# A change to a kernel

A Trainium2 kernel in raw Bass. Each change is traced through the code before it is run; then its result is given, and at the end why.

## The inputs

From the reference program:

~~~python
kernel_name = 'mk_gnn_ffn_d1_gnn_r8_0ffe34'
~~~

The reference program's inputs, by name, type and shape:

~~~text
x: float32 [6250, 256]
src: int32 [100000]
dst: int32 [100000]
L0_gnn_W: float32 [256, 256]
L0_gnn_att_src: float32 [8, 32]
L0_gnn_att_dst: float32 [8, 32]
L0_gnn_bias: float32 [256]
L0_gnn_ln_scale: float32 [256]
L0_gnn_ln_bias: float32 [256]
L0_ffn_W_gat: float32 [256, 16]
L0_ffn_att_src: float32 [4, 4]
L0_ffn_att_dst: float32 [4, 4]
L0_ffn_b_gat: float32 [16]
L0_ffn_ln_gamma: float32 [16]
L0_ffn_ln_beta: float32 [16]
L0_ffn_W1: float32 [4, 256, 512]
L0_ffn_b1: float32 [4, 512]
L0_ffn_W2: float32 [4, 512, 256]
L0_ffn_b2: float32 [4, 256]
L0_ffn_edge_index: int32 [2, 131072]
~~~

## The kernel

This version passes the check below. Parts that the changes do not touch are left out, as marked.

~~~python
import concourse.bass as bass
from concourse import mybir
from contextlib import ExitStack
N = 6250
T = 49
NP = T * 128
D = 256
BLK = 128
CH = 4
NSL = 4
CG = 8
RUN = 7
RING = 6
HB = 512
HC = 344
HW = HC + 50
LAST = N - 1 - 48 * 128
ONE = 2.0 ** 124 * 1024 / 1052
SPREAD = 16.0
PRE2 = 8
LATE = 3
class Tick:
    def __init__(self, sem):
        self.sem, self.n = sem, 0
    def one(self):
        self.n += 1
        return self.sem, 1
    def now(self):
        return self.sem, self.n
class Graph:
    pass
def build(nc, x_d, src_d, dst_d, W_d, as_d, ad_d, bias_d, lns_d, lnb_d, Wg_d, gas_d, gad_d, bg_d, gam_d, bet_d,
# ... lines 33 to 35 left out
    ALU = mybir.AluOpType
    ACT = mybir.ActivationFunctionType
    X = mybir.AxisListType.X
    ctx = ExitStack()
    with ctx:
        def sb(name, shape, dt=f32):
            return ctx.enter_context(nc.sbuf_tensor(name, shape, dt))
        def pb(name, shape, dt=f32):
            return ctx.enter_context(nc.psum_tensor(name, shape, dt))
        def sem(name):
            return ctx.enter_context(nc.semaphore(name))
        def sems(names):
            return [sem(n) for n in names.split()]
# ... lines 49 to 52 left out
        for q in (g1, g2):
# ... lines 54 to 61 left out
            q.table = nc.dram_tensor(f"table{q.n}", (NP, q.P), f32).ap()
            q.asrc = nc.dram_tensor(f"asrc{q.n}", (NP, q.H), f32).ap()
            q.tm_d = nc.dram_tensor(f"tm{q.n}", (2 * q.K * 128,), i16).ap()
# ... lines 65 to 77 left out
        def runs_of(i):
            return range(0 if i == 0 else (CG * i - 1) // RUN + 1, (CG * i + CG - 1) // RUN + 1)
        ROUNDS = NC2 // W2
# ... lines 81 to 85 left out
        Y_d = nc.dram_tensor("Y", (25, 4, 128, 2 * D), f32).ap()
# ... lines 87 to 106 left out
        iota = sb("iota", [128, 128])
        ident = sb("ident", [128, 128])
        ident16 = sb("ident16", [128, 128], b16)
        tri = sb("tri", [128, 128])
        ones = sb("ones", [128, 128])
        pidx = sb("pidx", [128, 9])
        rmask = sb("rmask", [128, 1])
# ... lines 114 to 132 left out
        DR = Sall[:, 2048:3072].bitcast(f16).rearrange("p (s n) -> p s n", s=2)
# ... lines 134 to 143 left out
        dlT_d = nc.dram_tensor("dlT1", (NC1, 128), f16).ap()
# ... lines 145 to 159 left out
        pbank = [pb(f"pb{i}", [128, 512]) for i in range(8)]
        sbank = [pbank[2], pbank[3], pbank[4]]
        z1b, z1c = (z.rearrange("p s c h -> p (s c h)").rearrange("p (s c h) -> p s c h", s=2, c=CG) for z in (zb, zc))
        def tmp(i, dt, n=1024):
            ap = big[:, i * 1024:i * 1024 + n]
            return ap.bitcast(dt) if dt != f32 else ap
        def xtmp(i, dt, n=1024):
            ap = x_f[:, i * 1024:i * 1024 + n]
            return ap.bitcast(dt) if dt != f32 else ap
# ... lines 169 to 176 left out
        FIRST, MORE, LAG = 4, 4, 9
        xgroups = [(0, FIRST), (FIRST, 10), (10, 20), (20, 34), (34, T)]
        XEND = [hi - 1 for _, hi in xgroups]
        def stats_by(i):
            return min(FIRST + MORE * (i + 1), T)
        ROOT_AT, FACTOR_AT = [2, 5, 9, 16, 25], [0, 2, 5, 9, 13]
        NB = 8
# ... lines 184 to 199 left out
        CT = [x_f[:, 7680 + 64 * n:7744 + 64 * n].bitcast(f16) for n in range(2)]
# ... lines 201 to 212 left out
        def turn_at(k):
            return 5 * k + 2
        def column(j):
            return j // HB * HB + j % 16 * (HB // 16) + j % HB // 16
        def hot_at(g):
            return 5 * (g // 4) + g % 4 + 3
# ... lines 219 to 228 left out
        dlT2_d = nc.dram_tensor("dlT2", (K2 * 128, 128), f16).ap()
# ... lines 230 to 235 left out
        NYB = len(Yb)
# ... lines 237 to 245 left out
        NW, NY = len(whole), len(whole) + len(pieces) // 3
        def Y_at(n, ei):
            if ei == 3:
                return xT[:, 2 * n:2 * n + 2, 0:D]
            k = n % NY
            z = whole[k][:, 512 * ei:512 * ei + 512] if k < NW else pieces[3 * (k - NW) + ei]
            return z.rearrange("p (t d) -> p t d", t=2)
        def wait_y(e, n):
            k = n % NY
            e.wait_ge(v_y, len(downs))
            e.wait_ge(l_y2[k], (16 if k < NW else 48) * (n // NY + 1) + y_base[k])
# ... lines 257 to 274 left out
        def outs(n):
            return min(8 * (n + 1 - len([k for k in pe_pairs if k <= n])), 4 * (T - len(pe_tiles)))
        def wait_read(e, n):
            if n in pe_pairs:
                e.wait_ge(p_dn, len(downs) + pe_tiles.index((n, 1)) + 1)
            else:
                e.wait_ge(v_out, outs(n))
# ... lines 282 to 290 left out
        l_g = sems("l_g0 l_g1 l_g2 l_g3")
        l_d1, s_dlT, v_oT, p_tp, a_w32, p_ad, v_z, a_ex, v_msg, p_sum, v_add = sems(
            "l_d1 s_dlT v_oT p_tp a_w32 p_ad v_z a_ex v_msg p_sum v_add")
        l_dr = sems("l_dr0 l_dr1")
        s_bF, v_mk, p_mk, s_dg, p_tot2, s_tm2, s_tails, s_base, p_ps, v_pk = sems(
# ... lines 296 to 302 left out
        s_self, a_self, s_start2, p_last = sems("s_self a_self s_start2 p_last")
        names2 = "v_st v_oh a_tw p_ad v_z a_ex v_ms p_sm v_wh v_ad"
        main2 = dict(zip(names2.split(), sems(" ".join(n + "2" for n in names2.split()))))
        main2["l_g"], main2["l_dr"] = sems("l_gg0 l_gg1 l_gg2"), sems("l_dq0 l_dq1")
# ... lines 307 to 319 left out
        left_d = nc.dram_tensor("left2", (128, J2), i16).ap()
# ... lines 321 to 358 left out
        LATE_FOLD = 34
        LEFT_AT = next(n for n, ops in enumerate(sort_slots) if ("left",) in ops) // CG
        def sort_at(n):
            return sort_slots[n] if n < len(sort_slots) else []
        def ffn_order():
            def up(bi):
                for f in range(4):
                    if groups[blk[bi][1]][1] == 4:
                        yield [("up", bi, f, 0)]
                        yield [("up", bi, f, 1)]
                    else:
                        yield [("up", bi, f, 0), ("up", bi, f, 1)]
            def down(bi):
                for j in range(groups[blk[bi][1]][1]):
                    yield [("down", bi, j)]
            yield from up(0)
            for bi in range(len(blk)):
                ups, dns = list(up(bi + 1)) if bi + 1 < len(blk) else [], list(down(bi))
                while ups or dns:
                    yield from ups[0:2] + dns[0:1]
                    ups, dns = ups[2:], dns[1:]
                if blk[bi][1] == 12 and blk[bi][0] + 2 < 4:
                    yield [("weights", blk[bi][0] + 2)]
        ffn_steps = list(ffn_order())
# ... lines 383 to 385 left out
        def ffn_at(n):
            return [op for s in ffn_steps[taken[n]:taken[n + 1]] for op in s] if n >= 0 else []
# ... lines 388 to 421 left out
        def sp_rows2(sp, m, n, base):
            r = n - 2 * base
            if r >= 2:
                sp.wait_ge(m["v_st"], r - 1)
            sp.dma_start(DR2[:, n % 2, :], dlT2_d[8 * n:8 * n + 8, :].rearrange("c n -> (c n)").partition_broadcast(128)).then_inc(
                m["l_dr"][n % 2], 16)
        def sp_edges2(sp, m, lo, hi, base, fill):
# ... lines 429 to 431 left out
            for i in range(lo, hi + 2):
                for u in range(4):
                    if u in (1, 2) and i + 1 < hi:
                        sp_rows2(sp, m, 2 * i + 1 + u, base)
                    for k in range(CH):
# ... lines 437 to 440 left out
        def sp_runs(sp, buf, ap, done):
            for lo, hi in ((0, 96), (96, FULL1)):
                sp.dma_start(buf[lo:hi, :], ap[lo * 896:hi * 896].rearrange("(p j) -> p j", j=896)).then_inc(done, 16)
            sp.dma_start(buf[FULL1:FULL1 + 1, 0:g1.E - 896 * FULL1], ap[896 * FULL1:g1.E].rearrange("(p j) -> p j", p=1)).then_inc(done, 16)
        def sp_far_peaks(sp):
            reg = sp.alloc_register("sp_farp")
            sp.wait_ge(s_flag, 2)
            sp.load([reg], flags[0:1, 1:2])
            with sp.If_ne(reg, 0):
                sp.wait_ge(s_farp, 1)
                sp_runs(sp, farD, dst_d, l_farp)
                sp_runs(sp, farS, src_d, l_farp)
            sp.free_register(reg)
        def sp_far(sp):
            reg = sp.alloc_register("sp_far")
            sp.load([reg], flags[0:1, 0:1])
            with sp.If_ne(reg, 0):
                sp.wait_ge(s_far, 1)
                sp_runs(sp, lastD, dst_d, l_far)
                sp_runs(sp, lastS, src_d, l_far)
                sp.dma_start(x_sb, g1.table.rearrange("(t p) r -> p t r", p=128)[:, :, 0:D]).then_inc(l_far, 16)
                sp.wait_ge(s_far, 2)
            sp.free_register(reg)
        def sync_program(sp):
# ... lines 465 to 479 left out
            for i in range(T):
                sp.wait_ge(a_hc, i + 1)
                sp.dma_start(g1.table[128 * i:128 * i + 128, :], hrow[i % 4]).then_inc(l_h[i % 4], 16)
                if i % 2 == 0 and i < 12:
                    t0 = 24 + 2 * i
                    sp.dma_start(x_sb[:, t0:t0 + 4, :], xv[:, t0:t0 + 4, :]).then_inc(x_first[t0 // 12 * 12][0], 16)
# ... lines 486 to 550 left out
            def yload(n):
                k = 1 if n == 24 else 2
                if n >= NY:
                    wait_read(sp, n - NY)
                if n % NY < NW:
                    sp.dma_start(whole[n % NY].rearrange("p (e c) -> p e c", e=3)[:, :, 0:k * D],
                                 Y_d[n, 0:3, :, 0:k * D].rearrange("e p c -> p e c")).then_inc(l_y2[n % NY], 16)
                else:
                    for ei in range(3):
                        sp.dma_start(pieces[3 * (n % NY - NW) + ei][:, 0:k * D], Y_d[n, ei, :, 0:k * D]).then_inc(l_y2[n % NY], 16)
# ... lines 561 to 580 left out
        def sp_true_peaks(sp, q, flagged, ready):
            reg = sp.alloc_register(f"sp_peak{q.n}")
            sp.wait_ge(s_flag, flagged)
            sp.load([reg], flags[0:1, q.n:q.n + 1])
            with sp.If_ne(reg, 0):
                sp.wait_ge(s_ready, ready)
                sp.dma_start(q.asrc.rearrange("(t p) h -> p t h", p=128), asall[:, :, 0:q.H]).then_inc(l_ta[q.n - 1], 16)
            sp.free_register(reg)
# ... lines 589 to 601 left out
        def g_edges2(g, m, lo, hi, base):
            for i in range(lo, hi):
                s, r = i % 3, i - base
                if m is main2 and i == 2:
                    g_true_peaks(g, g2, 3, 2)
                    g.wait_ge(s_tab, 2)
# ... lines 608 to 610 left out
                for k in range(W2):
                    c = i * W2 + k
                    if r >= 4 and k and k % 4 == 0:
                        g.wait_ge(m["p_sm"], W2 * (r - 4) + 7 + k)
                    g.indirect_dma_start(out=Gt2[s][:, k, :], out_offset=None, in_=g2.table,
                                         in_offset=bass.IndirectOffsetOnAxis(ap=g2.idx[:, c:c + 1], axis=0)).then_inc(m["l_g"][s], 16)
        def pool_program(g):
# ... lines 618 to 620 left out
            g.iota(iota16[:, :], [[1, 1136]], base=0, channel_multiplier=0, **imp).then_inc(s_c, 1)
            g.memset(ones[:, :], 1.0).then_inc(s_c, 1)
            g.memset(epsc[:, :], 1e-5).then_inc(s_c, 1)
            g.memset(ones16[:, :], 1.0).then_inc(s_c, 1)
            g.wait_ge(s_c, 6)
            for out, op in ((ident, ALU.is_equal), (tri, ALU.is_gt), (ident16, ALU.is_equal)):
                g.affine_select(out=out[:, :], in_=ones[:, :], compare_op=op, fill=0.0, base=0, pattern=[[1, 128]],
                                channel_multiplier=-1).then_inc(s_c, 1)
            g.affine_select(out=rmask[:, :], in_=ones[:, 0:1], compare_op=ALU.is_gt, fill=0.0, base=N - 48 * 128,
                            pattern=[[0, 1]], channel_multiplier=-1).then_inc(s_c, 1)
            gb = Tick(s_b3)
            g.wait_ge(l_w, 16 * 10)
            for out, row in ((bias3, biasB), (lnb3, lnbB)):
                rest = row
                for n in range(3):
                    g.tensor_copy(b3part, rest).then_inc(*gb.one())
                    g.wait_ge(*gb.now())
                    g.tensor_scalar(out if n == 0 else b3row, b3part, ident[:, n:n + 1], None, ALU.mult).then_inc(*gb.one())
                    if n < 2:
                        g.tensor_tensor(b3rest, rest, b3part, ALU.subtract).then_inc(*gb.one())
# ... lines 641 to 653 left out
            for i in range(NG1):
                for k in range(CG):
                    c = i * CG + k
                    if i >= 4 and k % 2 == 0:
                        g.wait_ge(p_sum, (i - 4) * CG + k + 2)
                    g.indirect_dma_start(out=G1[i % 4][:, k, :], out_offset=None, in_=g1.table,
# ... lines 660 to 713 left out
        def a_sort(a, op):
            if op[0] == "turn":
                k = op[1]
                a.wait_ge(p_hot, turn_at(k))
                a.copy(CT[k % 2], hot_bank[:, 0:128]).then_inc(a_av, 1)
            if op[0] == "hot":
                g = op[1]
                a.wait_ge(p_hot, hot_at(g))
                if g >= 4:
                    a.wait_ge(p_pl, 4 * (g - 3))
                a.activation(Av[g % 4], hot_bank[:, :], ACT.Relu).then_inc(a_av, 1)
        def a_ffn(a, op):
            if op[0] == "up" and op[3] == 1:
                _, bi, f, _ = op
                ei, gi = blk[bi]
                n, nt, b = 4 * bi + f, groups[gi][1], 5 + (4 * bi + f) % 2
                a.wait_ge(p_up, n + 1)
                if bi >= 2:
                    a.wait_ge(p_dn, last_down[bi - 2] + 1)
                a.activation(hh[:, bi % 2, f, 0:nt * 128], pbank[b][:, 0:nt * 128], ACT.Gelu,
                             bias=b1c[:, ei, f:f + 1]).then_inc(a_gel, 1)
        def a_edges2(a, m, lo, hi, base, fill, tag):
            regs = [a.alloc_register(f"acr{tag}_{k}") for k in range(W2)]
            nf = 0
            def tables(i, u):
                r = i - base
                a.load(regs[u * CH:u * CH + CH], g2.tm[0:1, i * W2 + u * CH:i * W2 + u * CH + CH])
                if u == 0 and r >= 2:
                    a.wait_ge(m["p_ad"], 4 * (r - 2) + 4)
                for k in range(u * CH, u * CH + CH):
                    t = a.copy(tabw[:, i % 2, 24 * k:24 * k + 24],
                               tab3f[:, bass.ds(a.snap(regs[k], min_val=0, max_val=T * 24), 24)])
                t.then_inc(m["a_tw"], 1)
            for u in range(4):
                tables(lo, u)
            for i in range(lo, hi + 2):
                for u in range(4):
                    for k in range(CH):
                        if u == 1 and k == 2 and lo <= i - 1 < hi:
                            r = i - 1 - base
                            a.wait_ge(m["v_z"], 4 * r + 4)
                            a.activation(Gt2[(i - 1) % 3][:, :, 16:20], z2[(i - 1) % 2], ACT.Exp).then_inc(m["a_ex"], 1)
                        if k == 0 and i + 1 < hi:
                            tables(i + 1, u)
                        if fill:
# ... lines 759 to 789 left out
        def scalar_program(a):
            a.wait_ge(s_c, 10)
            def deviations(k):
                lo, hi = xgroups[k]
                a.wait_ge(s_mv, k + 1)
                a.activation(rs1[:, lo:hi], mv1[:, lo:hi, 1], ACT.Sqrt, bias=epsc[:, :]).then_inc(a_rs, 1)
# ... lines 796 to 806 left out
            for lo, hi in ((5120, 6144), (9984, 11592), (11592, 13200)):
                a.activation(big[:, lo:hi], ones[:, 0:1].broadcast_to([128, hi - lo]), ACT.Copy, scale=0.0).then_inc(a_rs, 1)
            reg = a.alloc_register("a_run")
            def first_halves(i):
                for n in runs_of(i):
                    a.load([reg], g1.tm[0:1, 128 * K1 + n:128 * K1 + n + 1])
                    if n >= RING:
                        a.wait_ge(p_ad, (RUN * (n - RING) + RUN - 1) // CG + 1)
                    o = a.snap(reg, min_val=0, max_val=(T - 1) * 48)
                    a.activation(tabr[n % RING], tab31f[:, bass.ds(o, 48)], ACT.Copy, scale=maskA[:, n:n + 1]).then_inc(a_tabA, 1)
                    a.activation(tabs[n % RING], tab31f[:, bass.ds(o + 48, 48)], ACT.Copy, scale=maskB[:, n:n + 1]).then_inc(a_tabA, 1)
# ... lines 818 to 820 left out
            for i in range(NG1 + 1):
# ... lines 822 to 827 left out
                for k in range(CG):
                    if k == 3 and i >= 1:
                        a.wait_ge(v_z, 4 * e + 4)
                        a.activation(G1[e % 4][:, :, 256:264], z1b[:, e % 2, :, :], ACT.Exp).then_inc(a_ex, 1)
                    if k == 4 and i + 1 < NG1:
                        first_halves(i + 1)
                    for op in sort_at(i * CG + k):
# ... lines 835 to 891 left out
            for kind, q in out_a:
                n, j = pe_tiles[q]
                if kind == "diag":
                    if q >= 2:
                        a.wait_ge(p_dn, len(downs) + q - 1)
                    for ei in range(4):
                        t = a.activation(diag[:, q % 2, ei, :], ident[:, :], ACT.Copy, scale=gate[:, 2 * n + j, ei:ei + 1])
                    t.then_inc(a_sc, 1)
                else:
# ... lines 901 to 912 left out
        GE = [7, 15, 23, 31, 39, 45, 48]
        LASTG = len(GE) - 1
        GL = [0] + [e + 1 for e in GE[:-1]]
        def group_of(i):
            return next(g for g, e in enumerate(GE) if i <= e)
        def mid_order():
# ... lines 919 to 921 left out
            for k in range(200):
# ... lines 923 to 966 left out
                ready3 = max([ready3] + [g for n, g in late3 if n == k])
                if x_next == T and all(x[0] < k for x in late):
                    return vo, ao, po, go
        B3 = 2 * (3 + 3 + 2 + 2)
        mid_v, mid_a, mid_p, mid_g = mid_order()
        v_at, a_at, p_at, g_at = ({op: n + 1 for n, op in enumerate(o)} for o in (mid_v, mid_a, mid_p, mid_g))
        def mid_A(i):
            return pbank[5 + i % 2][:, 0:256]
        def mid_B(i):
            return pbank[(7, 4)[i % 2]][:, 0:256]
        def mid_F(g):
            return pbank[2 + g % 2][:, 0:24 * (GE[g] - GL[g] + 1)].rearrange("p (t c) -> p t c", c=24)
        def p_features(pe, q, Wx, i, m):
            M = q.F + 2 * q.H
            if i < T:
# ... lines 982 to 985 left out
                for k in range(2):
                    t = pe.transpose(pbank[m % 2][:, k * 128:k * 128 + 128], x_sb[:, i, k * 128:k * 128 + 128], ident[:, :])
                t.then_inc(p_tr, 1)
            if 0 <= i - 2 < T:
# ... lines 990 to 998 left out
        def p_map_row(pe, q, made, value, banks):
            pe.wait_ge(made, value)
            for k in range(q.K):
                t = pe.matmul(pbank[banks[k // 4]][0:1, 128 * (k % 4):128 * (k % 4) + 128], tcn[:, k:k + 1], ident[:, :],
                              start=True, stop=True)
            t.then_inc(p_tm, 1)
        def p_peaks(pe, q, n):
            H = q.H
            pe.wait_ge(s_pk, 2 * n + 1)
            pe.transpose(pbank[4][0:2 * H, 0:128], small[:, 0:2 * H], ident[:, :]).then_inc(p_pk, 1)
            pe.wait_ge(s_pk, 2 * n + 2)
            pe.matmul(pbank[4][:, 128:128 + 2 * H], ones[0:2 * H, :], small[0:2 * H, 0:2 * H], start=True, stop=True).then_inc(p_pk, 1)
        def peak_views(q):
            H = q.H
            return (Sb[:, 0, 1, 0:1], Sb[:, 0, 1, 8:8 + H],
                    (x_f[:, 1024:] if q.n == 1 else early)[:, 0:q.NCH * H].rearrange("p (c h) -> p c h", h=H), Sb[:, 1, 0, :],
                    Sb[:, 2:4, :, :].rearrange("p s c n -> p (s c n)")[:, 0:H * 128].rearrange("p (h n) -> p h n", n=128))
        def p_true_peaks(pe, q, flagged, ready):
            H = q.H
# ... lines 1018 to 1021 left out
            with pe.If_ne(reg, 0):
                pe.wait_ge(s_ready, ready)
                with pe.Fori(0, q.NCH) as i:
                    pe.wait_ge(xs["v"], 5)
                    for h in range(H):
                        pe.transpose(pbank[h // 4][:, 128 * (h % 4):128 * (h % 4) + 128], ZH[:, h, :], ident[:, :]).then_inc(xs["p"], 1)
                    pe.wait_ge(xs["p"], H)
                    pe.sem_inc(xs["end_p"], 1)
# ... lines 1030 to 1034 left out
        def p_far_sources(pe, width):
            with pe.Fori(0, T) as t:
                pe.wait_ge(xo["v"], 3)
                pe.transpose(pbank[0][:, 0:128], farH, ident[:, :]).then_inc(xo["p"], 1)
                pe.wait_ge(xo["v"], 4)
                pe.matmul(pbank[1][:, 0:width], farHT, farTab[:, 0:width], start=True, stop=True).then_inc(xo["p"], 1)
                pe.wait_ge(xo["p"], 2)
                pe.sem_inc(xo["end_p"], 1)
                pe.wait_ge(xo["go_p"], 1)
                pe.sem_clear(xo["go_p"])
        def p_far_peaks(pe):
# ... lines 1046 to 1048 left out
            with pe.If_ne(reg, 0):
                with pe.Fori(0, 896) as j:
                    p_far_sources(pe, 8)
                    with pe.Fori(0, T) as t:
                        pe.wait_ge(xs["v"], 3)
                        for h in range(8):
                            pe.transpose(pbank[h // 4][:, 128 * (h % 4):128 * (h % 4) + 128], farPH[:, h, :], ident[:, :]).then_inc(xs["p"], 1)
                        pe.wait_ge(xs["p"], 8)
                        pe.sem_inc(xs["end_p"], 1)
# ... lines 1058 to 1060 left out
        def p_far(pe):
            reg = pe.alloc_register("p_far")
            pe.load([reg], flags[0:1, 0:1])
            with pe.If_ne(reg, 0):
                with pe.Fori(0, 896) as j:
                    p_far_sources(pe, 264)
                    with pe.Fori(0, T) as t:
                        pe.wait_ge(xo["v"], 2)
                        pe.transpose(pbank[0][:, 0:128], farH, ident[:, :]).then_inc(xo["p"], 1)
                        pe.wait_ge(xo["v"], 3)
                        pe.matmul(pbank[1][:, 0:16], farHT, farTb, start=True, stop=True).then_inc(xo["p"], 1)
# ... lines 1072 to 1078 left out
        def p_left_sources(pe):
            with pe.Fori(0, T) as t:
                pe.wait_ge(xo["v"], 2)
                pe.transpose(pbank[0][:, 0:128], leftS, ident[:, :]).then_inc(xo["p"], 1)
                pe.wait_ge(xo["v"], 3)
                pe.matmul(pbank[1][:, 0:20], leftST, leftTab, start=True, stop=True).then_inc(xo["p"], 1)
                pe.wait_ge(xo["p"], 2)
                pe.sem_inc(xo["end_p"], 1)
                pe.wait_ge(xo["go_p"], 1)
                pe.sem_clear(xo["go_p"])
        def p_left_peaks(pe, ZH):
# ... lines 1090 to 1092 left out
            with pe.If_ne(reg, 0):
                with pe.Fori(0, J2) as j:
                    p_left_sources(pe)
                    with pe.Fori(0, T) as t:
                        pe.wait_ge(xs["v"], 3)
                        for h in range(4):
                            pe.transpose(pbank[0][:, 128 * h:128 * h + 128], ZH[:, h, :], ident[:, :]).then_inc(xs["p"], 1)
                        pe.wait_ge(xs["p"], 4)
                        pe.sem_inc(xs["end_p"], 1)
# ... lines 1102 to 1104 left out
        def p_left(pe):
# ... lines 1106 to 1108 left out
            with pe.If_ne(reg, 0):
                with pe.Fori(0, J2) as j:
                    p_left_sources(pe)
                    with pe.Fori(0, T) as t:
                        pe.wait_ge(xo["v"], 2)
                        pe.transpose(pbank[0][:, 0:128], leftS, ident[:, :]).then_inc(xo["p"], 1)
                        pe.wait_ge(xo["v"], 3)
                        pe.matmul(pbank[1][:, 0:8], leftST, leftTab[:, 0:8], start=True, stop=True).then_inc(xo["p"], 1)
# ... lines 1117 to 1123 left out
        def p_sort(pe, op):
# ... lines 1125 to 1130 left out
            if op == ("offsets", 0):
                pe.wait_ge(s_dg, 1)
                pe.matmul(pbank[7][:, 0:2 * T], ones[:, :], dg.rearrange("p w b -> p (w b)"), start=True, stop=True).then_inc(p_tot2, 1)
            if op[0] == "map":
                p_map_row(pe, g2, s_tm2, 1, (5, 6))
# ... lines 1136 to 1138 left out
                if b == 0:
                    pe.wait_ge(s_base, 1)
                    pe.wait_ge(s_map2, 4)
                for h in range(2):
                    n = 2 * b + h
                    if n >= 3:
                        pe.wait_ge(v_pk, n - 2)
                    pe.matmul(pbank[5 + n % 3][:, :], tri16, msk[(T + b) % 3][:, HB * h:HB * h + HB], start=True, stop=False)
                    pe.matmul(pbank[5 + n % 3][:, :], selq[:, b:b + 1].broadcast_to([128, 128]), base16[:, HB * h:HB * h + HB],
                              start=False, stop=True).then_inc(p_ps, 1)
            if op == ("codes", 8):
                pe.wait_ge(s_lane, 1)
                pe.matmul(pbank[7][:, 0:128], laneT.rearrange("p b j -> p (b j)"), ident16[:, :], start=True, stop=True).then_inc(p_hot, 1)
            if op[0] == "turn":
                k = op[1]
                if k == 0:
                    pe.wait_ge(s_lane, 2)
                else:
                    pe.wait_ge(a_av, turn_at(k) - 2)
                pe.matmul(hot_bank[:, 0:128], C16[k // 32][:, k % 32:8 * HB:HB // 16], ident16[:, :],
                          start=True, stop=True).then_inc(p_hot, 1)
            if op[0] == "hot":
                g = op[1]
                pe.wait_ge(a_av, hot_at(g) - 2)
                pe.matmul(hot_bank[:, :], CT[g // 4 % 2], lanes[:, g % 4 * 512:g % 4 * 512 + 512], start=True, stop=True).then_inc(
                    p_hot, 1)
            if op[0] == "place":
                j = op[1]
                n, w = j % NB, j // HB
                A = Av[j // 4 % 4][:, j % 4 * 128:j % 4 * 128 + 128]
                pe.wait_ge(v_bv, j + 1)
                pe.wait_ge(a_av, hot_at(j // 4) - 1)
                pe.matmul(pbank[5 + 2 * w][:, 0:HW], A, Bv[n], start=j % HB == 0, stop=j % HB == HB - 1).then_inc(p_pl, 1)
        def p_ffn(pe, op):
            if op[0] == "up":
                _, bi, f, k = op
                ei, gi = blk[bi]
                t0, nt = groups[gi]
                n, w, b = 4 * bi + f, ei % 2, 5 + (4 * bi + f) % 2
                if k == 0:
                    if f == 0 and gi == 0:
                        pe.wait_ge(l_w1[w], 32 * (ei // 2 + 1))
                    if n >= 2:
                        pe.wait_ge(a_gel, n - 1)
                t = pe.matmul(pbank[b][:, 0:nt * 128], W1s[:, w, k, f * 128:f * 128 + 128],
                              xT[:, t0:t0 + nt, k * 128:k * 128 + 128], start=k == 0, stop=k == 1)
                if k == 1:
                    t.then_inc(p_up, 1)
            if op[0] == "down":
                _, bi, j = op
                ei, gi = blk[bi]
                n, w = downs[(bi, j)], ei % 2
                b = (4, 7)[n % 2]
                if n >= 2:
                    pe.wait_ge(v_y, n - 1)
                for f in range(4):
                    if j == 0:
                        pe.wait_ge(a_gel, 4 * bi + f + 1)
                    t = pe.matmul(pbank[b][:, 0:D], hh[:, bi % 2, f, j * 128:j * 128 + 128], W2s[:, w, f, :], start=f == 0, stop=f == 3)
                t.then_inc(p_dn, 1)
        def p_edges2(pe, m, lo, hi, base, fill):
            nf = 0
            def lookups(n):
                i, u = divmod(n, 4)
                r = i - base
                pe.wait_ge(m["a_tw"], n - 4 * base + 1)
                pe.wait_ge(m["v_st"], 2 * r + u // 2 + 1)
                if r >= 2:
                    pe.wait_ge(m["v_z"], 4 * (r - 2) + 1)
                for k in range(u * CH, u * CH + CH):
                    t = pe.matmul(pbank[i % 2][:, 24 * k:24 * k + 24], ST2[:, k // 8, k % 8, :], tabw[:, i % 2, 24 * k:24 * k + 24],
                                  start=True, stop=True)
                t.then_inc(m["p_ad"], 1)
            for i in range(lo, hi + 2):
                for u in range(4):
                    for k in range(CH):
                        c = (i - 2) * W2 + u * CH + k
                        if c >= lo * W2:
                            rc = c - base * W2
                            if u == 0 and k == 0:
                                pe.wait_ge(m["v_ms"], 6 * (i - 2 - base) + 6)
                            if k == 0:
                                pe.wait_ge(m["v_oh"], 4 * (i - 2 - base) + u + 1)
                            if rc >= 16 and rc % 8 == 0:
                                pe.wait_ge(m["v_wh"], rc // 8 - 1)
                            pe.matmul(pbank[2 + c // 8 % 2][:, c % 8 * 60:c % 8 * 60 + 60], S2[:, i % 2, u * CH + k, :],
                                      Mb[i % 2][:, u * CH + k, :, :], start=True, stop=True).then_inc(m["p_sm"], 1)
                        if k == 0 and u >= 2 and i < hi:
                            lookups(4 * i + 2 * u - 4)
                            lookups(4 * i + 2 * u - 3)
                        if fill:
                            for op in ffn_at(nf):
                                p_ffn(pe, op)
                            nf += 1
        def tensor_program(pe):
            pe.wait_ge(s_c, 10)
            for i in range(T + 2):
                p_features(pe, g1, Wx1, i, i)
                if i == 1:
                    pe.wait_ge(s_fold, 1)
                    for k in range(2):
                        t = pe.matmul(pbank[7][:, 0:272], ones[:, :], Wx1[:, k, :], start=k == 0, stop=k == 1)
                    t.then_inc(p_cm, 1)
                if i == 30:
                    pe.wait_ge(s_cnt, 1)
                    pe.matmul(pbank[7][:, 128:129], ones[:, :], small[:, 0:1], start=True, stop=True)
                    pe.matmul(pbank[7][:, 0:128], dF[:, 0:1].broadcast_to([128, 128]), ident[:, :], start=True, stop=True).then_inc(p_tot, 1)
                if i == 44:
                    pe.wait_ge(s_map, 1)
                    for k in range(RUN):
                        t = pe.transpose(pbank[5 + k // 4][:, k % 4 * 128:k % 4 * 128 + 128], sF[:, 128 * k:128 * k + 128], ident[:, :])
                        if k in (3, RUN - 1):
                            t.then_inc(p_map, 1)
            pe.wait_ge(a_td, T)
            p_peaks(pe, g1, 0)
            p_far_peaks(pe)
            for i in range(NG1 + 2):
                if 1 <= i <= NG1:
                    pe.wait_ge(v_oT, i)
                    if i >= 2:
                        pe.wait_ge(a_w32, i - 1)
                    for k in range(CG):
                        t = pe.transpose(pbank[0][:, :].bitcast(b16)[:, k * 128:k * 128 + 128], ST1[:, (i - 1) % 2, k, :], ident16[:, :])
                    t.then_inc(p_tp, 1)
                for k in range(CG):
                    c = (i - 2) * CG + k
                    if c >= 0:
                        if k % 2 == 0:
                            pe.wait_ge(v_msg, 4 * (i - 2) + k // 2 + 1)
                        if k == 0:
                            pe.wait_ge(a_w32, i - 1)
                        m = c // RUN
                        if c % RUN == 0 and m >= 3:
                            pe.wait_ge(v_add, 2 * (m - 2))
                        pe.matmul(sbank[m % 3][:, 0:g1.R], S1[:, i % 2, k, :], G1[(i - 2) % 4][:, k, :], start=c % RUN == 0,
                                  stop=c % RUN == RUN - 1).then_inc(p_sum, 1)
                    if k == 4 and i < NG1:
                        pe.wait_ge(v_oT, i + 1)
                        if i >= 1:
                            pe.wait_ge(v_z, 4 * (i - 1) + 1)
                        pe.wait_ge(a_tabA, 2 * ((CG * i + CG - 1) // RUN + 1))
                        for n in range(CG):
                            r = (CG * i + n) // RUN % RING
                            pe.matmul(pbank[1][:, n * 48:n * 48 + 48], ST1[:, i % 2, n, :], tabr[r], start=True, stop=False)
                            t = pe.matmul(pbank[1][:, n * 48:n * 48 + 48], ST1[:, i % 2, n, :], tabs[r], start=False, stop=True)
                        t.then_inc(p_ad, 1)
                    for op in sort_at(i * CG + k):
                        p_sort(pe, op)
            p_far(pe)
            pe.wait_ge(s_idx2, 2)
            for k in range(K2):
                n = min(128, NC2 - 128 * k)
                t = pe.transpose(pbank[5 + k // 4][0:n, 128 * (k % 4):128 * (k % 4) + 128], g2.dl[:, 128 * k:128 * k + n], ident[:, :])
                if k % 4 == 3 or k == K2 - 1:
                    t.then_inc(p_d2, 1)
# ... lines 1294 to 1296 left out
            for kind, i in mid_p:
                if kind == "A":
                    pe.wait_ge(a_mid, a_at[("a1", i)])
                    if i >= 2:
                        pe.wait_ge(v_mid, v_at[("u", i - 2)])
                    pe.matmul(mid_A(i), ident[:, :], mx[:, i % 3, :], start=True, stop=False)
                    pe.matmul(mid_A(i), ones16[:, :], bias3, start=False, stop=True).then_inc(p_mid, 1)
                if kind == "B":
                    pe.wait_ge(a_mid, a_at[("a1", i)])
                    if i >= 2:
                        pe.wait_ge(v_mid, v_at[("l1", i - 2)])
                    pe.matmul(mid_B(i), ident[:, :], x_sb[:, i, :], start=True, stop=False)
                    pe.matmul(mid_B(i), ones16[:, :], lnb3, start=False, stop=True).then_inc(p_mid, 1)
                if kind == "tr":
# ... lines 1311 to 1313 left out
                    for k in range(2):
                        t = pe.transpose(pbank[i % 2][:, k * 128:k * 128 + 128], mx3[:, i % 2, k * 128:k * 128 + 128], ident[:, :])
                    t.then_inc(p_mid, 1)
                if kind == "ft":
                    g = group_of(i)
                    pe.wait_ge(a_mid, a_at[("xt", i)])
                    if i == GL[g] and g >= 2:
                        pe.wait_ge(v_mid, v_at[("et", g - 2)])
                        pe.wait_ge(a_mid, a_at[("hc", g - 2)])
# ... lines 1323 to 1325 left out
            pe.wait_ge(v_mid, len(mid_v))
            pe.matmul(pbank[7][:, 0:20], ident[:, LAST:LAST + 1].broadcast_to([128, 128]), acc2[:, T - 1, 0:20], start=True,
                      stop=True).then_inc(p_last, 1)
            p_peaks(pe, g2, 1)
# ... lines 1330 to 1337 left out
            for q, (n, j) in enumerate(pe_tiles):
# ... lines 1339 to 1343 left out
                for ei in range(4):
                    pe.matmul(pbank[q % 2][:, 0:D], diag[:, q % 2, ei, :], Y_at(n, ei)[:, j, :], start=ei == 0, stop=False)
                pe.matmul(pbank[q % 2][:, 0:D], ident[:, :], x_sb[:, 2 * n + j, :], start=False, stop=True).then_inc(p_dn, 1)
        def vector_program(v):
            c = Tick(s_v)
            def tile_counts(q, made):
                for k in range(q.K):
                    v.tensor_scalar(junk[:, 0:q.n * T], q.cum[:, :], pidx[:, k:k + 1], 0.0, ALU.is_le, ALU.add,
                                    accum_out=tcn[:, k:k + 1]).then_inc(*c.one())
                    v.wait_ge(*c.now())
                v.tensor_scalar(t128[:, 0:q.K], pidx[:, 0:q.K], q.cum[:, T - 1:T], -float(T), ALU.is_ge, ALU.mult).then_inc(*c.one())
                v.wait_ge(*c.now())
                v.tensor_tensor(tcn[:, 0:q.K], tcn[:, 0:q.K], t128[:, 0:q.K], ALU.add).then_inc(*c.one())
                v.wait_ge(*c.now())
                v.sem_inc(made, 1)
# ... lines 1359 to 1361 left out
            def stats(j):
                if j in x_first:
                    v.wait_ge(*x_first[j])
                v.bn_stats(bst[:, j, :], x_sb[:, j, :]).then_inc(*c.one())
            def whole_stats(j):
                v.wait_ge(*c.now())
                v.bn_aggr(mv1[:, j, :], bst[:, j, :]).then_inc(*((s_mv, 1) if j in XEND else c.one()))
# ... lines 1369 to 1430 left out
            def terms(e):
                v.wait_ge(p_ad, e + 1)
                if e:
                    v.wait_ge(v_z, 4 * e)
                v.tensor_reduce(adt[:, :, :], pbank[1][:, 0:CG * 48].rearrange("p (c w h) -> p c h w", w=3, h=16), X,
                                ALU.add).then_inc(v_z, 1)
            def rows(i):
                s = i % 2
                v.wait_ge(l_dr[s], 16 * (i // 2 + 1))
                if i >= 2:
                    v.wait_ge(p_tp, i - 1)
                v.tensor_scalar(ST1[:, s, :, :].rearrange("p c n -> p (c n)"), DR[:, s, :], pidx[:, 0:1], None,
                                ALU.is_equal).then_inc(v_oT, 1)
            def score(e):
                s = e % 2
                ar, zt = z1c[:, s, :, :], z1b[:, s, :, :]
                v.wait_ge(l_g[e % 4], 16 * CG * (e // 4 + 1))
                v.wait_ge(v_z, 4 * e + 1)
                v.tensor_tensor(ar, G1[e % 4][:, :, 256:264], adt[:, :, 0:8], ALU.add).then_inc(v_z, 1)
                v.wait_ge(v_z, 4 * e + 2)
                v.scalar_tensor_tensor(ar, ar, 0.2, ar, ALU.mult, ALU.max).then_inc(v_z, 1)
                v.wait_ge(v_z, 4 * e + 3)
                if e >= 2:
                    v.wait_ge(a_ex, e - 1)
                v.tensor_tensor(zt, ar, adt[:, :, 8:16], ALU.subtract).then_inc(v_z, 1)
            def messages(e, h):
                o = slice(2 * h, 2 * h + 2)
                hv = G1[e % 4][:, o, 0:256].rearrange("p c (h k) -> p c h k", k=32)
                if h == 0:
                    v.wait_ge(a_ex, e + 1)
                v.tensor_tensor(hv, hv, G1[e % 4][:, o, 256:264].unsqueeze(3).broadcast_to([128, 2, 8, 32]), ALU.mult).then_inc(v_msg, 1)
# ... lines 1462 to 1464 left out
            for i in range(NG1 + 2):
                for k in range(CG):
                    n = (i - 2) * CG + k
                    if n % RUN == 1 and n > RUN:
                        add(n // RUN - 1)
                    if 1 <= i <= NG1:
# ... lines 1471 to 1474 left out
                        if k >= 4:
                            messages(i - 1, k - 4)
                    if k == 1 and i < NG1:
                        rows(i)
                    for op in sort_at(i * CG + k):
# ... lines 1480 to 1601 left out
            def bc16(ap):
                return ap.unsqueeze(1).broadcast_to([128, T, 16])
            def col(ap, n):
                return ap.unsqueeze(2).broadcast_to([128, T, n])
            def heads(ap):
                return ap.rearrange("p t (h c) -> p t h c", c=4)
# ... lines 1608 to 1672 left out
        def v_map_row(v, q, made, value, banks, w):
            v.wait_ge(p_tm, value)
            for n, bank in enumerate(banks):
                m = min(512, 128 * q.K - 512 * n)
                o = w * 128 * q.K + 512 * n
                v.tensor_scalar(q.tmf[0:1, o:o + m], pbank[bank][0:1, 0:m], float(2 * q.H if w else q.AR), None,
                                ALU.mult).then_inc(made, 1)
        def v_index1(v, c, step):
# ... lines 1681 to 1737 left out
        def rstd(v, c, mv, rs, nb, lo, hi, n):
            v.wait_ge(a_rs, n)
            v.reciprocal(rs[:, lo:hi], rs[:, lo:hi]).then_inc(*c.one())
            v.wait_ge(*c.now())
            v.scalar_tensor_tensor(nb[:, lo:hi], mv[:, lo:hi, 0], -1.0, rs[:, lo:hi], ALU.mult, ALU.mult).then_inc(s_nb, 1)
        def shift_table(v, c, q, n):
            H = q.H
# ... lines 1745 to 1752 left out
            v.wait_ge(*c.now())
            v.tensor_scalar(small[0:2 * H, 0:2 * H], ident[0:2 * H, 0:2 * H], small[0:2 * H, 16:17], None, ALU.mult).then_inc(s_pk, 1)
            v.wait_ge(p_pk, 2 * n + 2)
            v.tensor_copy(q.peak[:, :], pbank[4][:, 128:128 + 2 * H]).then_inc(*c.one())
# ... lines 1757 to 1765 left out
        def finish_shift(v, c, q):
            H = q.H
# ... lines 1768 to 1785 left out
        def v_true_peaks(v, q, own):
            H = q.H
# ... lines 1788 to 2053 left out
        def v_sort(v, c, op, tile_counts):
            ident2 = ident[:, 0:T]
            if op[0] == "keys":
                v.wait_ge(a_td, T)
                v.memset(Z16, 0.0).then_inc(*c.one())
                v.tensor_copy(tri16, tri[:, :]).then_inc(*c.one())
                v.scalar_tensor_tensor(selq, ident2, 2048.0, ident[:, 64:64 + T], ALU.mult, ALU.add).then_inc(*c.one())
                v.tensor_tensor(sel2, ident2, ident[:, 64:64 + T], ALU.add).then_inc(*c.one())
                v.wait_ge(*c.now())
                v.memset(Z16[:, 48:49], 1.0).then_inc(*c.one())
# ... lines 2064 to 2086 left out
            if op == ("offsets", 0):
# ... lines 2088 to 2091 left out
                for h in range(2):
                    v.tensor_tensor_scan(inc2[:, HB * h:HB * h + HB], ones[:, 0:1].broadcast_to([128, HB]), cnt2[:, HB * h:HB * h + HB],
                                         0.0, ALU.mult, ALU.add).then_inc(*c.one())
                v.wait_ge(*c.now())
# ... lines 2096 to 2099 left out
            if op == ("offsets", 1):
# ... lines 2101 to 2109 left out
                for h in range(2):
                    v.tensor_tensor_scan(g2.cum[:, T * h:T * h + T], ones[:, 0:T], nch2[:, T * h:T * h + T], 0.0, ALU.mult,
                                         ALU.add).then_inc(*c.one())
                v.wait_ge(*c.now())
# ... lines 2114 to 2209 left out
            if op == ("fields", 5):
# ... lines 2211 to 2216 left out
                v.wait_ge(*c.now())
            if op[0] == "codes" and op[1] < 7:
                b = op[1]
                v.tensor_scalar(bitI, laneI, b, 1, ALU.logical_shift_right, ALU.bitwise_and).then_inc(*c.one())
# ... lines 2221 to 2261 left out
            if op[0] == "decode":
                w, step = op[1], op[2]
                R, E, M, L, A, Q = (t.bitcast(i32) for t in dcd)
# ... lines 2265 to 2333 left out
        def v_edges2(v, m, lo, hi, base, fill, tag, c0):
            regs = [v.alloc_register(f"dvr{tag}_{k}") for k in range(8)]
            nf = 0
            def onehot(n):
                i, u = divmod(n, 4)
                r = n - 4 * base
                if r >= 8:
                    v.wait_ge(m["p_sm"], (r - 8) * CH + CH)
                v.tensor_tensor(S2[:, i % 2, u * CH:u * CH + CH, :], iota16[:, 0:128].unsqueeze(1).broadcast_to([128, CH, 128]),
                                g2.dl16[:, n * CH:n * CH + CH].unsqueeze(2).broadcast_to([128, CH, 128]),
                                ALU.is_equal).then_inc(m["v_oh"], 1)
            def rows(i, h):
                r = 2 * (i - base) + h
                v.wait_ge(m["l_dr"][h], 16 * (i - base + 1))
                if r >= 2:
                    v.wait_ge(m["p_ad"], 2 * (r - 2) + 2)
                v.tensor_scalar(ST2[:, h, :, :].rearrange("p c n -> p (c n)"), DR2[:, h, :], pidx[:, 0:1], None,
                                ALU.is_equal).then_inc(m["v_st"], 1)
            def score(i):
                r, G, z = i - base, Gt2[i % 3], z2[i % 2]
                v.wait_ge(m["p_ad"], 4 * r + 4)
                v.tensor_reduce(ad2, pbank[i % 2][:, 0:W2 * 24].rearrange("p (c w h) -> p c h w", w=3, h=8), X, ALU.add).then_inc(m["v_z"], 1)
                v.wait_ge(m["v_z"], 4 * r + 1)
                v.wait_ge(m["l_g"][i % 3], 16 * W2 * (len([k for k in range(base, i + 1) if k % 3 == i % 3])))
                if r >= 2:
                    v.wait_ge(m["a_ex"], r - 1)
                v.tensor_tensor(z, G[:, :, 16:20], ad2[:, :, 0:4], ALU.add).then_inc(m["v_z"], 1)
                v.wait_ge(m["v_z"], 4 * r + 2)
                v.scalar_tensor_tensor(z, z, 0.2, z, ALU.mult, ALU.max).then_inc(m["v_z"], 1)
                v.wait_ge(m["v_z"], 4 * r + 3)
                v.tensor_tensor(z, z, ad2[:, :, 4:8], ALU.subtract).then_inc(m["v_z"], 1)
            def messages(i):
                r, G = i - base, Gt2[i % 3]
                hv = G[:, :, 0:16].rearrange("p c (h k) -> p c h k", k=4)
                G = G[:, :, 0:20]
# ... lines 2369 to 2383 left out
            def whole(n):
                v.wait_ge(m["p_sm"], 8 * (n - 2 * base) + 8)
                v.tensor_reduce(sums2[n % 2], pbank[2 + n % 2][:, 0:480].rearrange("p (c w r) -> p c r w", w=3, r=20), X,
                                ALU.add).then_inc(m["v_wh"], 1)
            def add(c):
                rc = c - base * W2
                rg = 4 * (c // CH % 2)
                if c % CH == 0:
                    v.load(regs[rg:rg + 4], g2.tm[0:1, c:c + CH])
                if rc % 8 == 0:
                    v.wait_ge(m["v_wh"], rc // 8 + 1)
                if rc:
                    v.wait_ge(m["v_ad"], rc - (c > two))
                o = (other if c >= two and c % 2 else acc2f)[:, bass.ds(v.snap(regs[rg + c % CH], min_val=0, max_val=T * g2.AR), 20)]
                v.tensor_tensor(o, o, sums2[c // 8 % 2][:, c % 8, :], ALU.add).then_inc(m["v_ad"], 1)
            two = (hi - 4) * W2
# ... lines 2400 to 2443 left out
        def _(e):
            sync_program(e)
        @block.scalar
        def _(e):
            scalar_program(e)
        @block.vector
        def _(e):
            vector_program(e)
        @block.tensor
        def _(e):
            tensor_program(e)
        @block.gpsimd
        def _(e):
            pool_program(e)
_INS = ['x', 'src', 'dst', 'L0_gnn_W', 'L0_gnn_att_src', 'L0_gnn_att_dst', 'L0_gnn_bias', 'L0_gnn_ln_scale',
        'L0_gnn_ln_bias', 'L0_ffn_W_gat', 'L0_ffn_att_src', 'L0_ffn_att_dst', 'L0_ffn_b_gat', 'L0_ffn_ln_gamma',
        'L0_ffn_ln_beta', 'L0_ffn_W1', 'L0_ffn_b1', 'L0_ffn_W2', 'L0_ffn_b2', 'L0_ffn_edge_index']
def kernel(**inputs):
# ... lines 2462 to 2467 left out
    for name in _INS:
        a = _np.ascontiguousarray(inputs[name])
        arrays[f"in_{name}_dram"] = a
        args.append(nc.dram_tensor(f"in_{name}_dram", a.shape, _mybir.dt.from_np(a.dtype), kind="ExternalInput").ap())
    args.append(nc.dram_tensor("out_0_dram", (N, D), _mybir.dt.float32, kind="ExternalOutput").ap())
# ... lines 2473 to 2476 left out
~~~

## The check

Each version is built for the chip and then run in the instruction-level simulator with its race detector on. The run must end, and the outputs must be finite and agree with the reference within bounds. A version can fail by a data race, a semaphore race, a deadlock, NaN or inf, wrong values, a read of memory that it has not written, or a refusal by the build. The simulator fills memory that was never written with NaN and refuses most reads of bytes that still belong to an earlier tile. The race detector takes semaphore waits and drains, with what follows from them, as order. Queue order serves between TensorE's matmuls and transposes, except in the row-tile case below; on another engine it does not order a compute instruction's write after an earlier compute instruction's read, whatever the distance. It also counts as data races, when nothing orders them, two engines on one PSUM bank and 32-partition quadrant, reads included; two matmuls from different row tiles of one tiling mode into one bank and quadrant; and two Pool instructions in which different Q7 cores both read or both write the same 16 partitions, the cores being counted from each operand's start partition. A wait on an engine's compute instruction covers its earlier compute instructions. Most reads of SBUF or PSUM bytes last written under another tensor's name are refused, padding included.

## Change 1, to the kernel above

~~~diff
--- before.py
+++ after.py
@@ -1196,15 +1196,20 @@
                         pe.wait_ge(a_gel, 4 * bi + f + 1)
                     t = pe.matmul(pbank[b][:, 0:D], hh[:, bi % 2, f, j * 128:j * 128 + 128], W2s[:, w, f, :], start=f == 0, stop=f == 3)
                 t.then_inc(p_dn, 1)
+        def p_turn_over(pe, bank, n):
+            for k in range(n):
+                pe.matmul(bank[:, 384:512], ident[:, :], ones[:, :], start=True, stop=True)
         def p_edges2(pe, m, lo, hi, base, fill):
             nf = 0
             def lookups(n):
                 i, u = divmod(n, 4)
                 r = i - base
+                if r >= 2:
+                    pe.wait_ge(m["v_z"], 4 * (r - 2) + 1)
+                if u in (0, 2):
+                    p_turn_over(pe, pbank[i % 2], 5)
                 pe.wait_ge(m["a_tw"], n - 4 * base + 1)
                 pe.wait_ge(m["v_st"], 2 * r + u // 2 + 1)
-                if r >= 2:
-                    pe.wait_ge(m["v_z"], 4 * (r - 2) + 1)
                 for k in range(u * CH, u * CH + CH):
                     t = pe.matmul(pbank[i % 2][:, 24 * k:24 * k + 24], ST2[:, k // 8, k % 8, :], tabw[:, i % 2, 24 * k:24 * k + 24],
                                   start=True, stop=True)
~~~

### Trace

1. The hunk's edits, in order.
 - New `p_turn_over(pe, bank, n)`: `n` matmuls of `ident` by `ones` into `bank[:, 384:512]`, each `start=True, stop=True`, with no increment.
 - In `lookups`, the `v_z` wait (for `r >= 2`) moves to the front.
 - For `u` 0 and 2, five of the new matmuls go into `pbank[i % 2]`, ahead of the `a_tw` and `v_st` waits.
 - The old `v_z` wait is deleted. No tile, semaphore or increment is added.

2. Operand check. `ident` and `ones` are `[128, 128]` fp32 in SBUF; the output is 128 partitions by 128 fp32 columns of one bank, bytes 1536 to 2047. All of it is legal for TensorE. Pool writes both operands under those names: `g.memset(ones[:, :], 1.0)` and the `affine_select` into `ident`, each with an increment of `s_c`. The program opens with `pe.wait_ge(s_c, 10)`. The counts printed are a wait at 6, three selects and the `rmask` select, which makes 10. Both writes are therefore ordered before any read here.

3. Does the new range overlap live columns? A lookup writes `24 * k : 24 * k + 24` for `k` in `u * CH` to `u * CH + 3`. With `u` = 3 the top is 24*15+24 = 384. The reduce reads `0:W2 * 24` = `0:384`. Columns 384 to 511 are read by nobody in this phase, so the data overlap closes. The bank is shared, however, so reader conflicts remain to be tested.

4. Does `start=True` spoil an open accumulation? The Trainium skill states that such a matmul clears the written bits of the whole 2 KiB bank on the quadrants written, leaving the data. Every lookup is itself `start=True, stop=True`, so none resumes a sum. Sums go to banks 2 and 3, `up` blocks to 5 and 6, `down` blocks to 4 and 7. No group is open in bank 0 or 1 when a filler runs.

5. Loop by hand. In `p_edges2` at step `i`, `u` = 2 issues `lookups(4i)` and `lookups(4i+1)`; `u` = 3 issues `4i+2` and `4i+3`. Fillers stand before `4i` and `4i+2`.
 - `r` = 5: before the first filler, `v_z >= 4*3+1 = 13`. That count comes from the reduce of `r` = 3, the last reader of the same bank: the later `z` operations read `ad2` and SBUF. So Vector is out of the bank before the filler writes.
 - Second filler of `r` = 5: the reduce of this group waits for `p_ad >= 4*5+4 = 24`, reached only by lookup `u` = 3, behind that filler on TensorE. Waiting on that instruction covers its earlier ones.
 - Last trip, `r` = hi-1-base: identical arithmetic; for `i >= hi` no lookup is issued.

6. First trips, `r` = 0 and 1: no `v_z` wait, and the fillers now precede `a_tw` and `v_st`. Can an earlier reader still be in bank 0 or 1? In the mid phase `tr` transposes into `pbank[i % 2]`, and each `ft` has `pe.wait_ge(a_mid, a_at[("xt", i)])`, the evacuation of tile `i`. The phase ends with `pe.wait_ge(v_mid, len(mid_v))`. By program order TensorE has met these before `p_edges2`. `p_peaks` uses bank 4 only and `p_last` bank 7.

7. Two other users of bank 0 are the branch bodies `p_true_peaks` and the leftover handlers. Their ends, and the call lines of `p_edges2`, are partly left out, so nothing is claimed there; the printed source loop does end on `pe.wait_ge(xo["go_p"], 1)`.

8. Could a second call with a new `base` meet the previous call's reduces? The old call runs to `i = hi + 1`, where it waits for `v_ms` at `6 * (hi - 1 - base) + 6`, the last group's messages. Those come after that group's reduce and score through the exponential. Both banks are free by then.

9. Does moving the wait create a cycle? The three waits have no increment by TensorE between them in the old order, so the same set must be satisfied before the first lookup. The `v_z` producer for `r-2` needs `p_ad` up to `4(r-2)+4`, already issued two steps earlier. Fillers raise no semaphore, so all `p_ad` thresholds stand.

10. After the edge phase, the `diag` matmuls reuse banks 0 and 1 from the same queue with `start=ei == 0` and a full overwrite of `0:D`. TensorE against TensorE in one row tile needs only queue order, and leftover ones at 384 to 511 lie outside `0:D`.

11. Weighing: no fault follows from the printed lines. The riskiest new access is the unguarded filler at `r` = 0 and 1; it is closed by the `ft` waits on `xt`, with the unseen branch bodies as the remaining doubt. The forecast is a passing run with unchanged values.

Verdict before the run: it passes the check (chance of passing: 90 in 100).

### Result

The version passed the check. It also gave the right result on a Trainium2 chip.

## Why change 1 passed

A near version failed with a data race:

~~~text
PsumBankConflict: PSUM bank conflict (core 0): DVE READ(pb1) and the earlier PE WRITE(pb1) both use PSUM bank 1, partitions 0-31, and nothing orders them: the earlier instruction is PE instruction #5513 and engine DVE is only synchronized with PE instructions through #5506.
Prior Instruction I-38354 :  PE Matmult out=[dt.float32@pb1_set+384:[[512, 128], [1, 128]]] in=[dt.float32@ones_set:[[128, 128], [1, 128]], dt.float32@ident_set:[[128, 128], [1, 128]]] start_tensor_calc=True stop_tensor_calc=True tile_size=(128, 128) tile_position=(0, 0) 
[cut]
~~~

From that version to this one:

~~~diff
--- before.py
+++ after.py
@@ -1197,7 +1197,7 @@
                     t = pe.matmul(pbank[b][:, 0:D], hh[:, bi % 2, f, j * 128:j * 128 + 128], W2s[:, w, f, :], start=f == 0, stop=f == 3)
                 t.then_inc(p_dn, 1)
-        def p_turn_over(pe, n):
+        def p_turn_over(pe, bank, n):
             for k in range(n):
-                pe.matmul(pbank[1][:, 384:512], ident[:, :], ones[:, :], start=True, stop=True)
+                pe.matmul(bank[:, 384:512], ident[:, :], ones[:, :], start=True, stop=True)
         def p_edges2(pe, m, lo, hi, base, fill):
             nf = 0
@@ -1205,8 +1205,10 @@
                 i, u = divmod(n, 4)
                 r = i - base
+                if r >= 2:
+                    pe.wait_ge(m["v_z"], 4 * (r - 2) + 1)
+                if u in (0, 2):
+                    p_turn_over(pe, pbank[i % 2], 5)
                 pe.wait_ge(m["a_tw"], n - 4 * base + 1)
                 pe.wait_ge(m["v_st"], 2 * r + u // 2 + 1)
-                if r >= 2:
-                    pe.wait_ge(m["v_z"], 4 * (r - 2) + 1)
                 for k in range(u * CH, u * CH + CH):
                     t = pe.matmul(pbank[i % 2][:, 24 * k:24 * k + 24], ST2[:, k // 8, k % 8, :], tabw[:, i % 2, 24 * k:24 * k + 24],
@@ -1227,6 +1229,4 @@
                             pe.matmul(pbank[2 + c // 8 % 2][:, c % 8 * 60:c % 8 * 60 + 60], S2[:, i % 2, u * CH + k, :],
                                       Mb[i % 2][:, u * CH + k, :, :], start=True, stop=True).then_inc(m["p_sm"], 1)
-                        if k == 0 and u in (0, 2):
-                            p_turn_over(pe, 5)
                         if k == 0 and u >= 2 and i < hi:
                             lookups(4 * i + 2 * u - 4)
~~~

The new matmuls write columns 384 to 511 of a bank whose columns 0 to 383 Vector reads in `score`: `pbank[i % 2][:, 0:W2 * 24]`. The ranges are disjoint, but the deciding rule, stated in the check and on the Trainium skill's PSUM page, goes by bank and 32-partition quadrant.

Order comes from two sides. Before the fillers, `pe.wait_ge(m["v_z"], 4 * (r - 2) + 1)` now stands first, so the reduce of group `r - 2`, the last reader of that bank, is done. After them, the group's own reduce waits for `p_ad` at `4 * r + 4`, reached only by the `u` = 3 lookup, queued behind both fillers. The reduce still running is that of `r - 1`, in the other bank.

The near version always wrote `pbank[1]`, from `p_edges2` itself at `u in (0, 2)`, outside the `lookups` waits. Its message has a Vector read of pb1 against a write at `pb1_set+384`, with Vector synchronized only through PE #5506 and the write at #5513. The reading instruction is cut off; likely it is the reduce of an odd group, met by fillers issued after that group's last lookup. Bank choice by `i % 2` and the placement after the `v_z` wait remove this.

The trace in hindsight. The forecast was right. Step 5 decided it: `v_z` at 13 for `r` = 5 is the reduce of `r` = 3, and `p_ad` at 24 is the `u` = 3 lookup of `r` = 5; both recount correctly.
Step 7 is false in "does end on `pe.wait_ge(xo["go_p"], 1)`": the last line printed in both source loops is `pe.sem_clear(xo["go_p"])`. The verdict does not depend on it.
Step 6 takes `xt` for the evacuation of bank `i % 2`, which rests on left-out lines. Step 7 leaves the branch bodies open, and step 8's chain through the exponential passes through the partly left-out `messages`. The pass settles the first-trip doubt of step 6 for the path run; the branches taken only on a flag are not shown to have run.

To carry over. When filler matmuls are added to a PSUM bank that another engine reads, check order by bank and quadrant rather than by column: the fillers must be ordered after the bank's last reader, for example by a wait on it, and before its next reader, for example by preceding the TensorE compute instruction whose increment that reader waits for.
